# A change to a kernel

A Trainium2 kernel in Tile. Each change is traced through the code before it is run; then its result is given, and at the end why.

## The inputs

From the reference program:

~~~python
kernel_name = 'mk_xattn_seq_d2_seqx_r4_39c4d2'
~~~

The reference program's inputs, by name, type and shape:

~~~text
x: float32 [16, 128, 512]
ctx_2048: float32 [16, 128, 512]
L0_xattn_ln1_w: float32 [512]
L0_xattn_ln1_b: float32 [512]
L0_xattn_ln2_w: float32 [512]
L0_xattn_ln2_b: float32 [512]
L0_xattn_maa_x: float32 [512]
L0_xattn_maa_w1: float32 [512, 160]
L0_xattn_maa_w2: float32 [5, 32, 512]
L0_xattn_maa_stack: float32 [1, 5, 512]
L0_xattn_time_decay: float32 [512]
L0_xattn_td_w1: float32 [512, 64]
L0_xattn_td_w2: float32 [64, 512]
L0_xattn_u: float32 [32, 16, 1]
L0_xattn_Wr: float32 [512, 512]
L0_xattn_Wk: float32 [512, 512]
L0_xattn_Wv: float32 [512, 512]
L0_xattn_Wg: float32 [512, 512]
L0_xattn_Wo: float32 [512, 512]
L0_xattn_gn_w: float32 [512]
L0_xattn_gn_b: float32 [512]
L0_xattn_ffn_maa_k: float32 [512]
L0_xattn_ffn_maa_r: float32 [512]
L0_xattn_Wfk: float32 [512, 512]
L0_xattn_Wfr: float32 [512, 512]
L0_xattn_Wfv: float32 [512, 512]
L1_xattn_Wn: float32 [128, 128]
L1_xattn_bn: float32 [128]
L1_xattn_Wm: float32 [128, 128]
L1_xattn_bm: float32 [128]
L1_xattn_Wl: float32 [128, 128]
L1_xattn_bl: float32 [128]
L1_xattn_Wo: float32 [128, 128]
L1_xattn_bo: float32 [128]
~~~

## The kernel

This version passes the check below.

~~~python
from contextlib import ExitStack, nullcontext
import concourse.bass as bass
import concourse.tile as tile
from concourse import mybir
from concourse._compat import with_exitstack
FP = mybir.dt.float32
FPR = mybir.dt.float32r
I32 = mybir.dt.int32
AF = mybir.ActivationFunctionType
ALU = mybir.AluOpType
AX = mybir.AxisListType
B, L, E, H, S = 16, 128, 512, 32, 16
EPS = 1e-5
(V_LN1W, V_LN1B, V_MAAX, V_TD, V_U, V_GNW, V_GNB, V_LN2W, V_LN2B, V_FMK, V_FMR) = range(11)
NV = 11
n = 2
G = B // n
NT = n * L
PRO = (1, 2, 4, 8, 16)
LEV = (4, 8, 16)
WOFF = {2: 0, 4: 64, 8: 96, 16: 112, 32: 120}
OFF = [0, 1, 2, 3, 4, 4]
ORDER = [3, 4, 2, 1, 0, 5]
DLY = [-0.2, 0.2, 0.0, 0.4, 0.8, 0.4]
EARLY = {0: [0, 1], 1: [2, 3], 2: [4, 5, 6, 7]}
LASTX = 2
@with_exitstack
def rwkv_xattn_kernel(ctx: ExitStack, tc: tile.TileContext, a: dict, out: bass.AP):
    nc = tc.nc
    const = ctx.enter_context(tc.tile_pool(name="const", bufs=1))
    small = ctx.enter_context(tc.tile_pool(name="small", bufs=4))
    ps = ctx.enter_context(tc.tile_pool(name="ps", bufs=1, space=bass.MemoryType.PSUM))
    dr = ctx.enter_context(tc.tile_pool(name="dr", bufs=2, space=bass.MemoryType.DRAM))
    sb = ctx.enter_context(tc.tile_pool(name="sb", bufs=2))
    sb1 = ctx.enter_context(tc.tile_pool(name="sb1", bufs=1))
    xpool = ctx.enter_context(tc.tile_pool(name="xp", bufs=2))
    PSB = dict(bx=2, c=2, pt=1, lv=1, ls=1, la=1)
    def T(tag, g=None, last=None):
        if g == G - 1 and last:
            tag = last
        return dict(tag=tag, bufs=PSB[tag])
    def load(name, shape, dt=FP):
        t = const.tile(shape, dt, name=name)
        nc.sync.dma_start(out=t, in_=a[name])
        return t
    def loadx(g):
        x = xpool.tile([128, n, 512], FP, name="x")
        nc.sync.dma_start(out=x, in_=a["x"][n * g : n * g + n].rearrange("b t e -> t b e"))
        return [x[:, b] for b in range(n)]
    def loadxn(g):
        t = [sb.tile([128, 512], FP, name="xn") for _ in range(n)]
        for b in range(n):
            nc.sync.dma_start(out=t[b], in_=a["x"][n * g + b])
        return t
    x0 = loadxn(0)
    vec = load("vec", [128, NV, 4])
    ident = load("ident", [128, 128])
    st = load("st", [128, 2, 4, B])
    w1 = load("maa_w1", [128, 4, 160])
    LATE = dict(td_w1=[128, 4, 64], td_w2=[128, 512], l1w=[128, 4, 128], l1b=[128, 4], emat=[128, 32], bdm=[128, 8, 16],
                lvm=[128, 3, 16], dgm=[128, 32])
    late = {k: const.tile(v, I32 if k in ("lvm", "dgm") else FP, name=k) for k, v in LATE.items()}
    td1, td2, l1w, l1b, emat, bdm, lvm, dgm = late.values()
    WnT, WmT, Wl, WoT = (l1w[:, i, :] for i in range(4))
    wcT = const.tile([128, 128], FP, name="wcT")
    cb = const.tile([128, 1], FP, name="cb")
    def load_late():
        for k in late:
            nc.sync.dma_start(out=late[k], in_=a[k])
        nc.vector.tensor_scalar(vec[:, V_GNW : V_GNB + 1, :], vec[:, V_GNW : V_GNB + 1, :], 0.5, None, ALU.mult)
        pc = ps.tile([128, 512], FP, name="pc", **T("ls"))
        nc.tensor.matmul(pc[:, 0:128], lhsT=Wl, rhs=WoT, start=True, stop=True)
        nc.tensor.matmul(pc[:, 128:129], lhsT=WoT, rhs=l1b[:, 2:3], start=True, stop=True)
        nc.vector.tensor_copy(wcT, pc[:, 0:128])
        nc.vector.tensor_tensor(cb, pc[:, 128:129], l1b[:, 3:4], ALU.add)
    mhalf = const.tile([128, 1], FP, name="mhalf")
    nc.gpsimd.memset(mhalf, -0.5)
    halft = const.tile([128, 1], FP, name="halft")
    nc.gpsimd.memset(halft, 0.5)
    stk = [const.tile([98, 5, 256], FPR, name=f"sk{i}") for i in range(2)]
    KX = const.tile([128, 4 * n, 8, 64], FP, name="KX")
    VX = const.tile([128, 4, 4, 128], FP, name="VX")
    AM = const.tile([128, n, 32, 32], FP, name="AM")
    PP = const.tile([128, 4, 516], FP, name="PP")
    def clear():
        for sk in stk:
            nc.gpsimd.memset(sk[96:98].bitcast(FP), 1.0)
        nc.gpsimd.memset(PP.rearrange("p a f -> p (a f)"), 0.0)
        nc.gpsimd.memset(KX.rearrange("p a h s -> p (a h s)"), 0.0)
        nc.gpsimd.memset(VX.rearrange("p c q f -> p (c q f)"), 0.0)
        nc.gpsimd.memset(AM.rearrange("p b h s -> p (b h s)"), 0.0)
    D = {}
    def rownorm(dst, xap, tag, how, ssum=None):
        sm = lambda nm, w=1: small.tile([128, w], FP, name=nm, tag=tag + nm)
        rs, nb = sm("rs"), sm("nb")
        lin = lambda o, i, scale, bias: nc.vector.tensor_scalar(o, i, scale, bias, ALU.mult, ALU.add)
        if how == "dve":
            st6, mv = sm("st6", 6), sm("mv", 2)
            nc.vector.bn_stats(st6, xap)
            nc.vector.bn_aggr(mv, st6)
            lin(nb, mv[:, 0:1], -1.0, 0.0)
            lin(rs, mv[:, 1:2], 1.0, EPS)
        else:
            if ssum is None:
                ssum = sm("su")
                nc.scalar.activation(dst, xap, AF.Identity, accum_out=ssum)
            lin(nb, ssum, -1.0 / E, 0.0)
            sq = sm("sq")
            nc.scalar.activation(dst, xap, AF.Square, bias=nb, accum_out=sq)
            lin(rs, sq, 1.0 / E, EPS)
        D["pow"] = nc.gpsimd.tensor_tensor(rs, rs, mhalf[:, 0:1], ALU.pow).ins
        nc.vector.tensor_tensor(nb, nb, rs, ALU.mult)
        nc.scalar.activation(dst, xap, AF.Identity, bias=nb, scale=rs)
    def axpb(dst, x, vi, y):
        for cc in range(4):
            nc.vector.scalar_tensor_tensor(dst[:, cc], x[:, cc], vec[:, vi, cc : cc + 1], y[:, cc], ALU.mult, ALU.add)
    w2s = const.tile([98, 5, 512], FPR, name="w2s")
    def stack_w2():
        a2 = a["maa_w2"].rearrange("p f e -> p (f e)")
        ws = w2s.rearrange("p f e -> p (f e)")
        for i in range(3):
            c = slice(1024 * i, min(1024 * i + 1024, 2560))
            w2 = sb.tile([128, 1024], FP, name="w2", tag="wb")[:, 0 : c.stop - c.start]
            for r in range(3):
                nc.sync.dma_start(out=w2[32 * r : 32 * r + 32], in_=a2[:, c])
            nc.vector.tensor_copy(ws[0:96, c], w2[0:96])
            nc.vector.tensor_tensor(ws[32:64, c], w2[32:64], ws[32:64, c].bitcast(FP), ALU.subtract)
        ms = sb.tile([128, 1024], FP, name="ms", tag="wb")[0:5]
        nc.sync.dma_start(out=ms[:, 0:512], in_=a["maa_stack"].rearrange("p f e -> (p f) e"))
        msh = sb.tile([128, 512], FPR, name="msh", tag="wb")[0:5]
        nc.vector.tensor_copy(msh, ms[:, 0:512])
        msl = sb.tile([128, 512], FPR, name="msl", tag="wc")[0:5]
        nc.vector.tensor_tensor(msl, ms[:, 0:512], msh.bitcast(FP), ALU.subtract)
        msD = dr.tile([2, 5, 512], FP, name="msD", bufs=1)
        nc.sync.dma_start(out=msD[0], in_=msh.bitcast(FP))
        nc.sync.dma_start(out=msD[1], in_=msl.bitcast(FP))
        nc.sync.dma_start(out=w2s[96:98].bitcast(FP), in_=msD)
    wvc = dr.tile([2, 128, 2, 512], FP, name="wvc", bufs=1)
    def center_wv():
        for m2 in range(2):
            wvs = sb.tile([128, 2, 512], FP, name="wvs", tag="wb")
            nc.sync.dma_start(out=wvs, in_=a["Wv"][m2])
            wv = wvs.rearrange("p m (h j) -> p (m h) j", j=16)
            mj = small.tile([128, 64], FP, name="mj", bufs=1)
            nc.vector.tensor_reduce(mj, wv, AX.X, ALU.add)
            nc.vector.tensor_scalar(mj, mj, 1.0 / S, None, ALU.mult)
            nc.vector.tensor_tensor(wv, wv, mj[:, :, None].to_broadcast([128, 64, 16]), ALU.subtract)
            nc.sync.dma_start(out=wvc[m2], in_=wvs)
    JORD = [0, 3, 1, 2, 4]
    def norm_T(xs, sidx, vw, vb, g, xT, how, ssum):
        xn = []
        for b in range(n):
            t = xs[b] if how == "dve" else sb.tile([128, 512], FP, name="xn")
            rownorm(t, xs[b], "ln", how, ssum[b])
            xn.append(t)
        nc.gpsimd.tensor_copy(xT[:, :, :, 0], st[:, sidx, :, n * g : n * g + n])
        for c0 in range(0, 4, 2):
            pt = ps.tile([128, 2, n, 128], FP, name="pt", **T("pt"))
            for c in range(2):
                for b in range(n):
                    nc.tensor.transpose(pt[:, c, b], xn[b][:, 128 * (c0 + c) : 128 * (c0 + c) + 128], ident)
            for c in range(2):
                cc = c0 + c
                nc.scalar.activation(xT[:, cc, :, 1:129], pt[:, c], AF.Identity,
                                     bias=vec[:, vb, cc : cc + 1], scale=vec[:, vw, cc : cc + 1])
    def wpair(nm, m2):
        late = nm in ("Wo", "Wfk", "Wfr", "Wfv")
        t = sb.tile([128, 2, 512], FP, name="wb", tag="wc" if late else "wb", bufs=2)
        nc.sync.dma_start(out=t, in_=wvc[m2] if nm == "Wv" else a[nm][m2])
        return t
    def proj(nm, xm, m2):
        pj = ps.tile([128, 2, NT], FP, name="pj", **T("bx"))
        wb = wpair(nm, m2).rearrange("p m (c f) -> p m c f", c=4)
        for m in range(2):
            for cc in range(4):
                nc.tensor.matmul(pj[:, m], lhsT=wb[:, m, cc, :], rhs=xm[:, cc], start=cc == 0, stop=cc == 3)
        return pj.rearrange("p c (b t) -> p c b t", b=n)
    def stageB(g):
        D.setdefault(g, {})
        yield
        x = x0 if g == 0 else loadxn(g)
        xaT = sb.tile([128, 4, n, 129], FP, name="xaT")
        norm_T(x, 1, V_LN1W, V_LN1B, g, xaT, "dve", (None, None))
        yield
        sx = sb.tile([128, 4, n, 128], FP, name="sx")
        nc.vector.tensor_tensor(sx, xaT[:, :, :, 0:128], xaT[:, :, :, 1:129], ALU.subtract)
        xq = sb1.tile([128, 4, n, 128], FP, name="xq", tag="gt")
        axpb(xq, sx, V_MAAX, xaT[:, :, :, 1:129])
        if g == 0:
            with tc.issue_after(D["pow"]):
                clear()
            stack_w2()
            load_late()
        p1 = ps.tile([128, 2, NT], FP, name="p1", **T("bx"))
        for k, f in enumerate((128, 32)):
            for cc in range(4):
                nc.tensor.matmul(p1[0:f, k], lhsT=w1[:, cc, 128 * k : 128 * k + f], rhs=xq[:, cc], start=cc == 0,
                                 stop=cc == 3)
        hl = sb1.tile([128, 2, 2, NT], FPR, name="thhl", tag="gt")
        th = sb.tile([128, 2, NT], FP, name="th", tag="xn")
        for k, f in enumerate((128, 32)):
            nc.scalar.activation(th[0:f, k], p1[0:f, k], AF.Tanh)
            nc.scalar.copy(hl[0:f, 0, k], th[0:f, k])
            nc.vector.tensor_tensor(hl[0:f, 1, k], th[0:f, k], hl[0:f, 0, k].bitcast(FP), ALU.subtract)
        sk = stk[g % 2]
        for i, f in enumerate(JORD):
            src = slice(32 * (f % 4), 32 * (f % 4) + 32)
            nc.vector.tensor_copy(sk[0:32, f], hl[src, 0, f // 4])
            nc.scalar.copy(sk[32:64, f], hl[src, 0, f // 4])
            (nc.vector.tensor_copy if i % 2 else nc.scalar.copy)(sk[64:96, f], hl[src, 1, f // 4])
        D[g].update(xaT=xaT, sx=sx)
        if g == 0:
            center_wv()
        yield
    def stageB2(g):
        d = D[g]
        xaT, sx, sk = d["xaT"], d["sx"], stk[g % 2]
        mixed = {}
        def mix(j):
            t = mixed.pop(j) if j in mixed else mix_(j)
            i = JORD.index(j)
            if i < 4:
                mixed[JORD[i + 1]] = mix_(JORD[i + 1])
            return t
        def mix_(j):
            xm = sb.tile([128, 4, n, 128], FP, name="xm", tag="xm")
            for c2 in range(2):
                px = ps.tile([128, 2, NT], FP, name="px", **T("bx"))
                for c in range(2):
                    cc = 2 * c2 + c
                    nc.tensor.matmul(px[:, c], lhsT=w2s[:, j, 128 * cc : 128 * cc + 128], rhs=sk[:, j],
                                     start=True, stop=True)
                sl = slice(2 * c2, 2 * c2 + 2)
                nc.vector.tensor_tensor(xm[:, sl], px.rearrange("p c (b t) -> p c b t", b=n), sx[:, sl], ALU.mult)
                nc.vector.tensor_tensor(xm[:, sl], xm[:, sl], xaT[:, sl, :, 1:129], ALU.add)
            return xm
        def do_w():
            xm = mix(1)
            pd = ps.tile([128, L], FP, name="pd", **T("bx"))
            for cc in range(4):
                for b in range(n):
                    nc.tensor.matmul(pd[64 * b : 64 * b + 64], lhsT=td1[:, cc, :], rhs=xm[:, cc, b], start=cc == 0,
                                     stop=cc == 3)
            dt = sb1.tile([128, L], FP, name="dt")
            nc.scalar.activation(dt, pd, AF.Tanh)
            w = sb1.tile([128, 4, n, 128], FP, name="w")
            pw = [ps.tile([128, 4, L], FP, name="pw", **T("bx")) for _ in range(n)]
            for m in range(4):
                for b in range(n):
                    f = slice(64 * b, 64 * b + 64)
                    nc.tensor.matmul(pw[b][:, m], lhsT=td2[f, 128 * m : 128 * m + 128], rhs=dt[f], start=True, stop=True)
            for m in range(4):
                for b in range(n):
                    nc.scalar.activation(w[:, m, b], pw[b][:, m], AF.Exp, bias=vec[:, V_TD, m : m + 1])
            nc.scalar.activation(w, w, AF.Exp, scale=-1.0)
            d["w"] = w
        def chan(nm, j, name):
            xm = mix(j)
            t = sb.tile([128, 4, n, 128], FP, name=name)
            for m2 in range(2):
                nc.scalar.copy(t[:, 2 * m2 : 2 * m2 + 2], proj(nm, xm, m2))
            d[name] = t
        def do_v():
            xm = mix(2)
            wbs = [wpair("Wv", m2) for m2 in range(2)]
            vt = sb.tile([128, n, 512], FP, name="vt")
            for b in range(n):
                pv = ps.tile([128, 512], FP, name="pv", **T("bx"))
                for m in range(4):
                    nc.tensor.matmul(pv, lhsT=xm[:, m, b], rhs=wbs[m // 2][:, m % 2], start=m == 0, stop=m == 3)
                nc.scalar.copy(vt[:, b], pv)
            d["vt"] = vt
            vD = d["vD"] = dr.tile([128, n, 512], FP, name="vD")
            nc.sync.dma_start(out=vD, in_=vt)
        def do_g():
            xm = mix(4)
            gt = sb1.tile([128, 4, n, 128], FP, name="gt", tag="gt")
            for m2 in range(2):
                pj4 = proj("Wg", xm, m2)
                sl = slice(2 * m2, 2 * m2 + 2)
                nc.scalar.activation(gt[:, sl], pj4, AF.Tanh, scale=0.5)
                nc.vector.scalar_tensor_tensor(gt[:, sl], gt[:, sl], 1.0, pj4, ALU.add, ALU.mult)
            gD = dr.tile([128, 4, n, 128], FP, name="gD", bufs=4)
            d["last"] = nc.sync.dma_start(out=gD, in_=gt)
            d["gD"] = gD
        for j in JORD:
            (lambda: chan("Wk", 0, "k"), do_w, do_v, lambda: chan("Wr", 3, "r"), do_g)[j]()
            yield
    def stageR(g):
        d = D[g]
        k, r, w, vt = d["k"], d["r"], d["w"], d["vt"]
        wl = sb1.tile([128, 4 * n, 124], FP, name="wl")
        src = w.rearrange("p c b t -> p (c b) t")
        for m in PRO:
            v = src.rearrange("p a (k s) -> p a k s", s=2)
            dst = wl[:, :, WOFF[2 * m] : WOFF[2 * m] + 64 // m]
            nc.vector.tensor_tensor(dst, v[:, :, :, 0], v[:, :, :, 1], ALU.mult)
            src = dst
        kf, rf = (t.rearrange("p c b t -> p (c b) t") for t in (k, r))
        s0 = sb1.tile([128, n, 4, 16], FP, name="s0")
        nc.sync.dma_start(out=s0.rearrange("p b c j -> p (b c j)"), in_=a["s0"][g])
        sm = small.tile([128, n, 4], FP, name="sm")
        nc.vector.tensor_reduce(sm, s0, AX.X, ALU.add)
        nc.vector.tensor_scalar(sm, sm, 1.0 / S, None, ALU.mult)
        nc.vector.tensor_tensor(s0, s0, sm[:, :, :, None].to_broadcast([128, n, 4, 16]), ALU.subtract)
        dg = PP.rearrange("p a (s q) -> p a s q", s=4)
        four = lambda t, b, o, k: t[:, :, b].rearrange("p a (q s) -> p a s q", s=4)[:, :, o : o + k]
        ru = sb1.tile([128, 4, n, 128], FP, name="ru", tag="at")
        for cc in range(4):
            nc.scalar.activation(ru[:, cc], r[:, cc], AF.Identity, scale=vec[:, V_U, cc : cc + 1])
        def pairs(b):
            tt = lambda o, x, y: nc.vector.tensor_tensor(o, x, y, ALU.mult)
            tt(dg[:, :, :, 0:128:4], four(ru, b, 0, 4), four(k, b, 0, 4))
            tt(dg[:, :, 0:3, 1:129:4], four(r, b, 1, 3), four(k, b, 0, 3))
            kw = sb1.tile([128, 4, 2, 32], FP, name="kw")
            tt(kw, four(k, b, 0, 2), four(w, b, 1, 2))
            tt(dg[:, :, 0:2, 2:129:4], four(r, b, 2, 2), kw)
            tt(kw[:, :, 0], kw[:, :, 0], w[:, :, b, 2:128:4])
            tt(dg[:, :, 0, 3:129:4], r[:, :, b, 3:128:4], kw[:, :, 0])
            pq = ps.tile([128, 512], FP, name="pq", **T("lv"))
            for cc in range(4):
                nc.tensor.matmul(pq[32 * cc : 32 * cc + 32], lhsT=emat, rhs=PP[:, cc, 0:512], start=True, stop=True)
            pc = sb1.tile([128, 512], FP, name="pc4", tag="kt")
            nc.scalar.copy(pc, pq)
            p4 = ps.tile([128, 4, 4, 32], FP, name="p4", **T("pt"))
            for q in range(4):
                nc.tensor.transpose(p4[:, q].rearrange("p c h -> p (c h)"), pc[:, 128 * q : 128 * q + 128], ident)
            for cc in range(4):
                nc.vector.copy_predicated(
                    AM[:, b, 8 * cc : 8 * cc + 8].rearrange("p h (q s) -> p h q s", s=4),
                    dgm.rearrange("p (q s) -> p q s", s=4)[:, None].to_broadcast([128, 8, 8, 4]),
                    p4[:, :, cc, 0:8].rearrange("p s h -> p h s")[:, :, None].to_broadcast([128, 8, 8, 4]))
        def expand(li):
            m = LEV[li]
            ks = sb1.tile([128, 4 * n, 64], FP, name="ks", tag="sq")
            nc.scalar.copy(ks.rearrange("p a (q m) -> p a q m", m=m),
                           kf.rearrange("p a (q s m) -> p a q s m", s=2, m=m)[:, :, :, 0])
            for h in range(8):
                p = slice(16 * h, 16 * h + 16)
                nc.sync.dma_start(out=KX[p, :, h], in_=ks[p])
        def wblock(m, half):
            if m == 1:
                return w.rearrange("p c b (q s) -> p (c b) q s", s=2)[:, :, :, half : half + 1]
            v = wl[:, :, WOFF[m] : WOFF[m] + 128 // m].rearrange("p a (q s) -> p a q s", s=2)[:, :, :, half : half + 1]
            return v if m == 1 else v.to_broadcast([128, 4 * n, 64 // m, m])
        def decay(t, m, half):
            v = t.rearrange("p a (q s m) -> p a q s m", s=2, m=m)[:, :, :, half]
            nc.vector.tensor_tensor(v, v, wblock(m, 1 - half), ALU.mult)
        for b in range(n):
            pairs(b)
            yield
        decay(kf, 1, 0)
        decay(kf, 2, 0)
        expand(0)
        decay(kf, 4, 0)
        decay(rf, 1, 1)
        decay(rf, 2, 1)
        yield
        for li, m in enumerate(LEV):
            pl = []
            for b in range(n):
                t = ps.tile([128, 512], FP, name="pl", **T("lv"))
                for cc in range(4):
                    for c in range(4):
                        cs = slice(32 * c, 32 * c + 32)
                        nc.tensor.matmul(t[cs, 128 * cc : 128 * cc + 128], lhsT=r[:, cc, b, cs],
                                         rhs=KX[:, n * cc + b, :, 16 * c : 16 * c + 16], start=True, stop=True)
                nc.vector.copy_predicated(
                    AM[:, b].rearrange("p h (q s m) -> p h q s m", s=2, m=m)[:, :, :, 0],
                    lvm[:, li].rearrange("p (q m) -> p q m", m=m)[:, None].to_broadcast([128, 32, 16 // m, m]),
                    t.rearrange("p (h q m) -> p h q m", h=32, m=m))
                yield
            decay(rf, m, 1)
            if li < 2:
                expand(li + 1)
                decay(kf, 2 * m, 0)
            yield
        y = sb1.tile([128, n, 512], FP, name="y")
        var = small.tile([128, n, 32], FP, name="var", bufs=2)
        for b in range(n):
            for q in range(4):
                nc.sync.dma_start(out=VX[32 * q : 32 * q + 32, :, q],
                                  in_=d["vD"][:, b, 128 * q : 128 * q + 128].rearrange("(c s) f -> s c f", s=32))
            pk = ps.tile([128, 512], FP, name="pk", **T("pt"))
            for cc in range(4):
                nc.tensor.transpose(pk[:, 128 * cc : 128 * cc + 128], k[:, cc, b], ident)
            kt = sb1.tile([128, 512], FP, name="kt")
            nc.scalar.copy(kt, pk)
            Sx = sb1.tile([128, 4, 4, 8, 16], FP, name="Sx")
            Sc = s0[:, b, :, None, :].to_broadcast([128, 4, 4, 16])
            def spread(c, src):
                o = Sx[:, c].rearrange("p m (a q) j -> p m a (q j)", a=2)
                nc.vector.tensor_tensor(o, src, bdm.rearrange("p (a q) j -> p a (q j)", a=2)[:, None].to_broadcast([128, 4, 2, 64]), ALU.mult)
            nc.vector.tensor_tensor(Sx[:, 0], s0[:, b, :, None, :].to_broadcast([128, 4, 8, 16]),
                                    bdm[:, None].to_broadcast([128, 4, 8, 16]), ALU.mult)
            vb = vt[:, b].rearrange("p (q x j) -> p x q j", q=4, x=8)
            yield
            for c in range(3):
                cs = slice(32 * c, 32 * c + 32)
                pu = ps.tile([128, 4, 4, 16], FP, name="pu", **T("lv"))
                for cc in range(4):
                    for hf in range(2):
                        f = slice(64 * hf, 64 * hf + 64)
                        nc.tensor.matmul(pu[f, cc], lhsT=kt[cs, 128 * cc + 64 * hf : 128 * cc + 64 * hf + 64],
                                         rhs=vb[cs, 2 * cc + hf], start=True, stop=True)
                wc = wl.rearrange("p (c b) s -> p c b s", b=n)[:, :, b, WOFF[32] + c]
                Sn = sb.tile([128, 4, 4, 16], FP, name="Sn")
                nc.vector.tensor_tensor(Sn, Sc, wc[:, :, None, None].to_broadcast([128, 4, 4, 16]), ALU.mult)
                nc.vector.tensor_tensor(Sn, Sn, pu, ALU.add)
                spread(c + 1, Sn.rearrange("p m q j -> p m (q j)")[:, :, None].to_broadcast([128, 4, 2, 64]))
                Sc = Sn
                yield
            at = sb1.tile([128, 8, 128], FP, name="at")
            for x4 in range(2):
                pa = ps.tile([128, 4, 128], FP, name="pa", **T("pt"))
                for x in range(4):
                    nc.tensor.transpose(pa[:, x], AM[:, b, 4 * (4 * x4 + x) : 4 * (4 * x4 + x) + 4].rearrange("p h s -> p (h s)"), ident)
                nc.scalar.copy(at[:, 4 * x4 : 4 * x4 + 4], pa)
            yield
            po = ps.tile([128, 512], FP, name="po", **T("lv"))
            for cc in range(4):
                for c in range(4):
                    cs = slice(32 * c, 32 * c + 32)
                    nc.tensor.matmul(po[cs, 128 * cc : 128 * cc + 128], lhsT=r[:, cc, b, cs],
                                     rhs=Sx[:, c, cc].rearrange("p h j -> p (h j)"), start=True, stop=True)
                for x in (2 * cc, 2 * cc + 1):
                    for c in range(4):
                        cs = slice(32 * c, 32 * c + 32)
                        nc.tensor.matmul(po[cs, 64 * x : 64 * x + 64], lhsT=at[:, x, cs],
                                         rhs=VX[:, c, :, 16 * x : 16 * x + 16], start=False, stop=True,
                                         skip_group_check=True)
            yield
            nc.scalar.copy(y[:, b], po)
            sq = sb1.tile([128, 512], FP, name="sq")
            nc.scalar.activation(sq, y[:, b], AF.Square)
            nc.vector.tensor_reduce(var[:, b], sq.rearrange("p (h j) -> p h j", j=16), AX.X, ALU.add)
            yield
        v, t, rs = (small.tile([128, n, 32], FP, name=q, bufs=2) for q in ("gv", "gt", "gr"))
        nc.vector.tensor_scalar(v, var, 1.0 / S, EPS, ALU.mult, ALU.add)
        nc.vector.tensor_scalar(t.bitcast(I32), v.bitcast(I32), 1, None, ALU.logical_shift_right)
        nc.vector.tensor_scalar(rs.bitcast(I32), t.bitcast(I32), -1, 0x5F3759DF, ALU.mult, ALU.add)
        for _ in range(4):
            nc.vector.tensor_tensor(t, rs, rs, ALU.mult)
            nc.vector.scalar_tensor_tensor(t, t, -0.5, v, ALU.mult, ALU.mult)
            nc.vector.scalar_tensor_tensor(rs, t, 1.5, rs, ALU.add, ALU.mult)
        y4 = y.rearrange("p b (h j) -> p (b h) j", j=16)
        nc.vector.tensor_tensor(y4, y4, rs.rearrange("p b h -> p (b h)")[:, :, None].to_broadcast([128, n * 32, 16]), ALU.mult)
        d["y"] = y
        yield
    def behind(g):
        return tc.issue_after(D[g]["last"].ins) if g < G else nullcontext()
    def stageC(g):
        d = D[g]
        with behind(g + 1):
            x = d["x"] = loadx(g)
            wo = [wpair("Wo", m2) for m2 in range(2)]
        d["ssum"] = [None, None]
        yT = sb1.tile([128, 4, n, 128], FP, name="yT")
        gt = sb1.tile([128, 4, n, 128], FP, name="gt2", tag="xk2")
        nc.sync.dma_start(out=gt, in_=d["gD"])
        for b in range(n):
            pt = ps.tile([128, 4, 128], FP, name="py", **T("pt"))
            for m in range(4):
                nc.tensor.transpose(pt[:, m], d["y"][:, b, 128 * m : 128 * m + 128], ident)
            for m in range(4):
                nc.scalar.activation(yT[:, m, b], pt[:, m], AF.Identity, bias=vec[:, V_GNB, m : m + 1],
                                     scale=vec[:, V_GNW, m : m + 1])
        nc.vector.tensor_tensor(yT, yT, gt, ALU.mult)
        xcT = sb1.tile([128, 4, n, 129], FP, name="xcT")
        sx2 = sb1.tile([128, 4, n, 128], FP, name="sx2")
        xk2 = sb1.tile([128, 4, n, 128], FP, name="xk2")
        def tokmajor(wname, act, use, wbs=None):
            wbs = wbs or [wpair(wname, m2) for m2 in range(2)]
            for b in range(n):
                pt = ps.tile([128, 512], FP, name="ptk", **T("c"))
                for m in range(4):
                    nc.tensor.matmul(pt, lhsT=act[:, m, b], rhs=wbs[m // 2][:, m % 2], start=m == 0, stop=m == 3)
                use(b, pt)
        def add(b, y, nm):
            su = small.tile([128, 1], FP, name=nm)
            nc.vector.scalar_tensor_tensor(x[b], y, 1.0, x[b], ALU.mult, ALU.add, accum_out=su)
            return su
        ssum = [None, None]
        def use_o(b, p):
            ssum[b] = add(b, p, "su2")
        tokmajor("Wo", yT, use_o, wo)
        yield
        norm_T(x, 0, V_LN2W, V_LN2B, g, xcT, "act", ssum)
        xc = xcT[:, :, :, 1:129]
        nc.vector.tensor_tensor(sx2, xcT[:, :, :, 0:128], xc, ALU.subtract)
        axpb(xk2, sx2, V_FMK, xc)
        axpb(sx2, sx2, V_FMR, xc)
        yield
        kk = sb1.tile([128, 4, n, 128], FP, name="kk", tag="yT")
        for m2 in range(2):
            pj = ps.tile([128, 2, NT], FP, name="pj", **T("c"))
            wb = wpair("Wfk", m2).rearrange("p m (c f) -> p m c f", c=4)
            for m in range(2):
                for cc in range(4):
                    nc.tensor.matmul(pj[:, m], lhsT=wb[:, m, cc, :], rhs=xk2[:, cc], start=cc == 0, stop=cc == 3)
            q = kk[:, 2 * m2 : 2 * m2 + 2]
            nc.scalar.activation(q, pj.rearrange("p c (b t) -> p c b t", b=n), AF.Relu)
            nc.scalar.activation(q, q, AF.Square)
        yield
        def use_r(b, p):
            t = sx2[:, :, b]
            nc.scalar.activation(t, p.rearrange("p (c t) -> p c t", c=4), AF.Tanh, scale=0.5)
            nc.scalar.activation(t, t, AF.Identity, scale=0.5, bias=halft)
        tokmajor("Wfr", sx2, use_r)
        yield
        def use_f(b, p):
            r = sx2[:, :, b]
            nc.vector.tensor_tensor(r, r, p.rearrange("p (c t) -> p c t", c=4), ALU.mult)
            xv = x[b].rearrange("p (c t) -> p c t", c=4)
            su = small.tile([128, 1], FP, name="su3")
            nc.vector.scalar_tensor_tensor(xv, r, 1.0, xv, ALU.mult, ALU.add, accum_out=su)
            d["ssum"][b] = su
        tokmajor("Wfv", kk, use_f)
        yield
    def inorm(xap, tag, how, ssum=None, tile_=dict(tag="l1n", bufs=1)):
        xn = sb.tile([128, 512], FP, name="l1n", **tile_)
        rownorm(xn, xap, tag, how, ssum)
        return xn
    def context(g, b):
        i = b % 2
        xs = sb1.tile([128, 512], FP, name="xs", tag=("yT", "xk2")[i])
        nc.sync.dma_start(out=xs, in_=a["ctx"][n * g + b])
        xsn = inorm(xs, "xs", "dve", None, dict(tag="e", bufs=2))
        mv = sb1.tile([128, 1024], FP, name="MVe", tag=("xcT", "sx2")[i])
        pm = ps.tile([128, 512], FP, name="pm", **T("ls"))
        nc.tensor.matmul(pm, lhsT=WmT, rhs=xsn, start=True, stop=True)
        nc.scalar.activation(mv[:, 0:512], pm, AF.Identity, bias=l1b[:, 1:2])
        pV = ps.tile([128, 512], FP, name="pV", **T("la"))
        for sc in range(4):
            sl = slice(128 * sc, 128 * sc + 128)
            nc.tensor.matmul(pV[:, sl], lhsT=xs[:, sl], rhs=wcT, start=True, stop=True)
        nc.scalar.copy(mv[:, 512:1024], pV)
        mvD = dr.tile([128, 1024], FP, name="mvD", bufs=16)
        nc.sync.dma_start(out=mvD, in_=mv)
        D.setdefault(g, {}).setdefault("mvD", []).append(mvD)
    def stageE(gs):
        for g in gs:
            for b in range(n):
                context(g, b)
                yield
    def stageX(g):
        d = D[g]
        d["MV"] = []
        for b in range(n):
            if g == G - 1:
                mv = sb.tile([128, 1024], FP, name="MVl", tag="xm")
            else:
                mv = sb.tile([128, 1024], FP, name="MV")
            with behind(g + 2):
                nc.sync.dma_start(out=mv, in_=d["mvD"][b])
            d["MV"].append(mv)
            yield
    def stageLb(g, b):
        d = D[g]
        xb = d["x"][b]
        mv = d["MV"][b]
        Mm, Vc = mv[:, 0:512], mv[:, 512:1024].rearrange("p (c t) -> p c t", c=4)
        xh = inorm(xb, "xh", "act", d["ssum"][b])
        pn = ps.tile([128, 512], FP, name="pn", **T("ls", g, ("pt", "bx")[b]))
        nc.tensor.matmul(pn, lhsT=WnT, rhs=xh, start=True, stop=True)
        Mn = sb.tile([128, 512], FP, name="Mn")
        nc.scalar.activation(Mn, pn, AF.Identity, bias=l1b[:, 0:1])
        for tt in range(4):
            tsl = slice(128 * tt, 128 * tt + 128)
            pS = ps.tile([128, 512], FP, name="pS", **T("ls", g, ("c", "lv")[b]))
            nc.tensor.matmul(pS, lhsT=Mn[:, tsl], rhs=Mm, start=True, stop=True)
            nm = small.tile([128, 3], FP, name="nm")
            nc.vector.tensor_reduce(nm[:, 0:1], pS, AX.X, ALU.max, negate=True)
            e = sb.tile([128, 512], FP, name="e")
            nc.scalar.activation(e, pS, AF.Exp, bias=nm[:, 0:1], accum_out=nm[:, 1:2])
            nc.vector.reciprocal(nm[:, 2:3], nm[:, 1:2])
            nc.scalar.activation(e, e, AF.Identity, scale=nm[:, 2:3])
            pA = ps.tile([128, 4, 128], FP, name="pA", **T("la", g, ("ls", "la")[b]))
            for sc in range(4):
                nc.tensor.transpose(pA[:, sc], e[:, 128 * sc : 128 * sc + 128], ident)
            AT = sb1.tile([128, 4, 128], FP, name="AT")
            nc.scalar.copy(AT, pA)
            pO = ps.tile([128, 128], FP, name="pO", **T("la", g, ("pt", "bx")[b]))
            for sc in range(4):
                nc.tensor.matmul(pO, lhsT=Vc[:, sc], rhs=AT[:, sc], start=sc == 0, stop=sc == 3)
            nc.vector.scalar_tensor_tensor(xb[:, tsl], pO, cb, xb[:, tsl], ALU.add, ALU.add)
            yield
        nc.sync.dma_start(out=out[n * g + b], in_=xb)
        yield
    def stageL(g):
        gens = [stageLb(g, b) for b in range(n)]
        while gens:
            for q in list(gens):
                try:
                    next(q)
                except StopIteration:
                    gens.remove(q)
            yield
    def interleave(streams):
        live = [[0, cnt, gen, dl, key] for gen, cnt, dl, key in streams]
        while live:
            live.sort(key=lambda s: s[3] + s[0] / s[1])
            s = next(s for s in live if all((q, s[4][1]) in done for q in NEED[s[4][0]]))
            try:
                next(s[2])
                s[0] += 1
            except StopIteration:
                live.remove(s)
                done.add(s[4])
    ST = [(stageB, 3), (stageB2, 5), (stageR, 30), (stageC, 5), (stageL, 6), (stageX, 2)]
    NEED = [(), (0,), (1,), (2,), (3, 5), (), ()]
    done = set()
    def step_of(k, g):
        if k == 5 and g == G - 1:
            return g + LASTX
        return g + OFF[k]
    for step in range(G + max(OFF)):
        streams = []
        for k in ORDER:
            for g in range(G):
                if step_of(k, g) == step:
                    streams.append((ST[k][0](g), ST[k][1], DLY[k], (k, g)))
        if step in EARLY:
            gs = EARLY[step]
            streams.append((stageE(gs), 2 * len(gs), 1, (6, step)))
        interleave(streams)
def _prep(np, inp):
    f = lambda nm: np.asarray(inp[nm])
    def rows(w):
        return w.reshape(4, 128, -1).transpose(1, 0, 2)
    def pairs(w):
        return w.reshape(2, 2, 128, 512).transpose(0, 2, 1, 3)
    def blocks(w):
        return pairs(w.reshape(4, 128, 4, 128).transpose(2, 1, 0, 3).reshape(4, 128, 512))
    L0 = lambda nm: f("L0_xattn_" + nm)
    L1 = lambda nm: f("L1_xattn_" + nm)
    r = {}
    r["x"] = f("x")
    ctx = f("ctx_2048")
    r["ctx"] = ctx
    for nm in ("Wk", "Wr", "Wg", "Wfk"):
        r[nm] = blocks(L0(nm).T)
    r["Wv"] = pairs(L0("Wv").T.reshape(512, 8, 4, 16).transpose(0, 2, 1, 3).reshape(512, 512))
    for nm in ("Wo", "Wfr", "Wfv"):
        r[nm] = pairs(L0(nm).T)
    r["maa_w1"] = rows(L0("maa_w1"))
    r["td_w1"] = rows(L0("td_w1"))
    r["td_w2"] = np.concatenate([L0("td_w2")] * 2)
    r["maa_w2"] = L0("maa_w2").transpose(1, 0, 2)
    r["maa_stack"] = L0("maa_stack").reshape(1, 5, 512)
    vs = [L0("ln1_w"), L0("ln1_b"), L0("maa_x"), L0("time_decay"), L0("u").reshape(512), L0("gn_w"),
          L0("gn_b"), L0("ln2_w"), L0("ln2_b"), L0("ffn_maa_k"), L0("ffn_maa_r")]
    r["vec"] = np.stack(vs).reshape(NV, 4, 128).transpose(2, 0, 1)
    r["st"] = ctx[:, 0:2].reshape(B, 2, 4, 128).transpose(3, 1, 2, 0)
    s0 = ctx[:, 2:18].reshape(G, n, 4, 8, 16, 16)
    r["s0"] = s0.transpose(0, 3, 4, 1, 2, 5).reshape(G, 128, n * 64)
    r["l1w"] = np.stack([L1("Wn").T, L1("Wm").T, L1("Wl"), L1("Wo").T], axis=1)
    r["l1b"] = np.stack([L1("bn"), L1("bm"), L1("bl"), L1("bo")], axis=1)
    r["ident"] = np.eye(128, dtype=np.float32)
    p = np.arange(128)
    r["emat"] = (p[:, None] // 16 == np.arange(32)).astype(np.float32)
    r["bdm"] = np.repeat(r["emat"][:, 0:8, None], 16, 2)
    t = p % 32
    q = np.arange(16)
    lv = []
    for m in LEV:
        s = q // m * 2 * m + q % m
        lv.append((t[:, None] // (2 * m) == s // (2 * m)) & (t[:, None] % (2 * m) >= m))
    r["lvm"] = np.stack(lv, 1).astype(np.int32)
    r["dgm"] = (t[:, None] // 4 == np.arange(32) // 4).astype(np.int32)
    return {k: np.ascontiguousarray(v) for k, v in r.items()}
def kernel(**inputs):
    import numpy as _np
    import concourse.bacc as _bacc
    import concourse.tile as _tile
    from concourse import mybir as _mybir
    from concourse.bass_utils import run_bass_kernel_spmd as _run
    nc = _bacc.Bacc("TRN2", target_bir_lowering=False, num_devices=1, dynamic_dma_scratch_size=1024)
    arrays, args = {}, {}
    for name, v in _prep(_np, inputs).items():
        arrays[f"in_{name}_dram"] = v
        args[name] = nc.dram_tensor(f"in_{name}_dram", v.shape, _mybir.dt.from_np(v.dtype), kind="ExternalInput").ap()
    o = nc.dram_tensor("out_0_dram", (B, L, E), FP, kind="ExternalOutput").ap()
    with _tile.TileContext(nc, schedule_with_timeline_sim=True) as tc:
        rwkv_xattn_kernel(tc, args, o)
    r = _run(nc, [arrays], core_ids=[0])
    return r.results[0]["out_0_dram"]
~~~

## The check

Each version is built for the chip and then run in the instruction-level simulator with its race detector on. The run must end, and the outputs must be finite and agree with the reference within bounds. A version can fail by a data race, a semaphore race, a deadlock, NaN or inf, wrong values, a read of memory that it has not written, or a refusal by the build. The simulator fills memory that was never written with NaN and refuses most reads of bytes that still belong to an earlier tile. Tile gives a tile its slot at its first write; tiles of one tag take their slots in the order in which the code first writes them, while other ready work may be reordered; a deadlock over slots is found when the kernel is built.

## Change 1, to the kernel above

~~~diff
--- before.py
+++ after.py
@@ -19,11 +19,10 @@
 PRO = (1, 2, 4, 8, 16)
 LEV = (4, 8, 16)
 WOFF = {2: 0, 4: 64, 8: 96, 16: 112, 32: 120}
-OFF = [0, 1, 2, 3, 4, 4]
-ORDER = [3, 4, 2, 1, 0, 5]
-DLY = [-0.2, 0.2, 0.0, 0.4, 0.8, 0.4]
-EARLY = {0: [0, 1], 1: [2, 3], 2: [4, 5, 6, 7]}
-LASTX = 2
+B_, B2_, R_, C_, L_, X_, E_ = range(7)
+WHEN = {B_: (0.0, 0.35, 3), B2_: (0.5, 1.0, 5), R_: (1.25, 0.95, 28), C_: (2.35, 0.8, 5), L_: (3.2, 0.8, 6), X_: (3.0, 0.2, 2),
+        E_: (0.3, 0.22, 2)}
+LASTX = 2.0
 @with_exitstack
 def rwkv_xattn_kernel(ctx: ExitStack, tc: tile.TileContext, a: dict, out: bass.AP):
     nc = tc.nc
@@ -166,7 +165,7 @@
     def wpair(nm, m2):
         late = nm in ("Wo", "Wfk", "Wfr", "Wfv")
         t = sb.tile([128, 2, 512], FP, name="wb", tag="wc" if late else "wb", bufs=2)
-        nc.sync.dma_start(out=t, in_=wvc[m2] if nm == "Wv" else a[nm][m2])
+        D["dma"] = nc.sync.dma_start(out=t, in_=wvc[m2] if nm == "Wv" else a[nm][m2]).ins
         return t
     def proj(nm, xm, m2):
         pj = ps.tile([128, 2, NT], FP, name="pj", **T("bx"))
@@ -260,6 +259,7 @@
             for m2 in range(2):
                 nc.scalar.copy(t[:, 2 * m2 : 2 * m2 + 2], proj(nm, xm, m2))
             d[name] = t
+            d["first"] = d.get("first", D["dma"])
         def do_v():
             xm = mix(2)
             wbs = [wpair("Wv", m2) for m2 in range(2)]
@@ -281,14 +281,14 @@
                 nc.scalar.activation(gt[:, sl], pj4, AF.Tanh, scale=0.5)
                 nc.vector.scalar_tensor_tensor(gt[:, sl], gt[:, sl], 1.0, pj4, ALU.add, ALU.mult)
             gD = dr.tile([128, 4, n, 128], FP, name="gD", bufs=4)
-            d["last"] = nc.sync.dma_start(out=gD, in_=gt)
+            nc.sync.dma_start(out=gD, in_=gt)
             d["gD"] = gD
         for j in JORD:
             (lambda: chan("Wk", 0, "k"), do_w, do_v, lambda: chan("Wr", 3, "r"), do_g)[j]()
             yield
     def stageR(g):
         d = D[g]
-        k, r, w, vt = d["k"], d["r"], d["w"], d["vt"]
+        k, r, w = d["k"], d["r"], d["w"]
         wl = sb1.tile([128, 4 * n, 124], FP, name="wl")
         src = w.rearrange("p c b t -> p (c b) t")
         for m in PRO:
@@ -393,7 +393,7 @@
                 nc.vector.tensor_tensor(o, src, bdm.rearrange("p (a q) j -> p a (q j)", a=2)[:, None].to_broadcast([128, 4, 2, 64]), ALU.mult)
             nc.vector.tensor_tensor(Sx[:, 0], s0[:, b, :, None, :].to_broadcast([128, 4, 8, 16]),
                                     bdm[:, None].to_broadcast([128, 4, 8, 16]), ALU.mult)
-            vb = vt[:, b].rearrange("p (q x j) -> p x q j", q=4, x=8)
+            vb = d["vt"][:, b].rearrange("p (q x j) -> p x q j", q=4, x=8)
             yield
             for c in range(3):
                 cs = slice(32 * c, 32 * c + 32)
@@ -448,7 +448,7 @@
         d["y"] = y
         yield
     def behind(g):
-        return tc.issue_after(D[g]["last"].ins) if g < G else nullcontext()
+        return tc.issue_after(D[g]["first"]) if g < G else nullcontext()
     def stageC(g):
         d = D[g]
         with behind(g + 1):
@@ -538,11 +538,10 @@
         mvD = dr.tile([128, 1024], FP, name="mvD", bufs=16)
         nc.sync.dma_start(out=mvD, in_=mv)
         D.setdefault(g, {}).setdefault("mvD", []).append(mvD)
-    def stageE(gs):
-        for g in gs:
-            for b in range(n):
-                context(g, b)
-                yield
+    def stageE(g):
+        for b in range(n):
+            context(g, b)
+            yield
     def stageX(g):
         d = D[g]
         d["MV"] = []
@@ -596,34 +595,37 @@
                 except StopIteration:
                     gens.remove(q)
             yield
-    def interleave(streams):
-        live = [[0, cnt, gen, dl, key] for gen, cnt, dl, key in streams]
-        while live:
-            live.sort(key=lambda s: s[3] + s[0] / s[1])
-            s = next(s for s in live if all((q, s[4][1]) in done for q in NEED[s[4][0]]))
-            try:
-                next(s[2])
-                s[0] += 1
-            except StopIteration:
-                live.remove(s)
-                done.add(s[4])
-    ST = [(stageB, 3), (stageB2, 5), (stageR, 30), (stageC, 5), (stageL, 6), (stageX, 2)]
-    NEED = [(), (0,), (1,), (2,), (3, 5), (), ()]
-    done = set()
-    def step_of(k, g):
-        if k == 5 and g == G - 1:
-            return g + LASTX
-        return g + OFF[k]
-    for step in range(G + max(OFF)):
-        streams = []
-        for k in ORDER:
-            for g in range(G):
-                if step_of(k, g) == step:
-                    streams.append((ST[k][0](g), ST[k][1], DLY[k], (k, g)))
-        if step in EARLY:
-            gs = EARLY[step]
-            streams.append((stageE(gs), 2 * len(gs), 1, (6, step)))
-        interleave(streams)
+    STAGE = {B_: stageB, B2_: stageB2, R_: stageR, C_: stageC, L_: stageL, X_: stageX, E_: stageE}
+    done, ended = {}, set()
+    def ready(k, g, i):
+        got = lambda q, m=None: (q, g) in ended if m is None else (q, g) in ended or done.get((q, g), 0) >= m
+        if k == B2_:
+            return got(B_)
+        if k == R_:
+            return got(B2_, 3) and (i < 10 or got(B2_))
+        if k == C_:
+            return got(R_)
+        if k == L_:
+            return got(C_) and got(X_)
+        if k == X_:
+            return got(E_)
+        return True
+    live = []
+    for k, (at, ln, cnt) in WHEN.items():
+        for g in range(G):
+            t = at + g * ln if k == E_ else g + LASTX if (k, g) == (X_, G - 1) else g + at
+            live.append([t, ln / cnt, k, g, STAGE[k](g)])
+    while live:
+        live.sort(key=lambda q: q[0])
+        q = next(q for q in live if ready(q[2], q[3], done.get((q[2], q[3]), 0)))
+        key = (q[2], q[3])
+        try:
+            next(q[4])
+            q[0] += q[1]
+            done[key] = done.get(key, 0) + 1
+        except StopIteration:
+            live.remove(q)
+            ended.add(key)
 def _prep(np, inp):
     f = lambda nm: np.asarray(inp[nm])
     def rows(w):
~~~

### Trace

1. The diff, hunk by hunk.
 - Constants: `OFF`, `ORDER`, `DLY` and `EARLY` go; `WHEN` gives each stage a start, a length and a count, and `LASTX` becomes 2.0.
 - `wpair`: stores `D["dma"]`, the instruction of the weight load (tags `wb`/`wc`, unchanged).
 - `chan`: sets `d["first"]` once per group.
 - `do_g`: drops `d["last"]`; the store to `gD` stays.
 - `stageR`: `vt` is no longer fetched at the top but at `vb = d["vt"][:, b]...`.
 - `behind`: anchors on `first` instead of `last`.
 - `stageE`: takes one group.
 - Driver: one global time-sorted list with `ready`. It changes trace order, and so can change the order in which a shared tag is claimed. No tile, shape, PSUM bank count or tag size changes.

2. Step times from `q[0] += q[1]`, for group g with G = 8.
 - B: g+0, .117, .233, stop at .35.
 - B2: k at .5, r at .7, w at .9, v at 1.1, g at 1.3, stop at 1.5.
 - R: from 1.25, spacing .0339.
 - C: 2.35, 2.51, 2.67, 2.83, 2.99, stop at 3.15.
 - X: 3.0, 3.1. L: from 3.2, spacing .133.
 - E(g), absolute: .3+.22g, spacing .11. E(0) starts at .3; E(7) runs at 1.84 and 1.95.

3. Does R read a key before it exists? R opens with `k, r, w = d["k"], d["r"], d["w"]`. `ready` wants `got(B2_, 3)`. `JORD = [0, 3, 1, 2, 4]` makes the first three yields follow k, r and do_w, so all three keys are set. The remaining new read is `d["vt"]`, and `d["vD"]` beside it. Yields before them: 2 for pairs, 1, then 3·(2+1) = 9, in total 12. The read happens in the call with i = 12, and `i < 10 or got(B2_)` has required B2 to be ended since i = 10. Both keys exist.

4. R's total is 12 + 2·7 + 1 = 27 yields, against a count of 28 in `WHEN` and 30 before. The count only sets spacing; the end comes from `StopIteration`, at g+1.25+27·.0339 = g+2.17. R(g+1) starts at g+2.25, so two R stages never overlap in the trace. That matters for `po`: it is written in one step with `**T("lv")` (one buffer) and read after a `yield` by `nc.scalar.copy(y[:, b], po)`. The only other user of `lv` is L(7), which starts at 10.2, after R(7) ends at 9.17.

5. Single-buffer tiles that cross steps, where a new order could make a slot cycle.
 - `w`: R(g) reads it in `pairs` (calls 1 and 2), in the `PRO` loop and in `decay(kf, 1, 0)`/`decay(rf, 1, 1)` in call 3, about g+1.32. Later decays use `m` of 2 or more and go to `wl`. `w` of g+1 is first written at g+1.9. Closed.
 - `wl`, `s0`, `kt`, `Sx`: inside R only, closed by step 4.
 - `y`: first written by R(g+1) near g+2.86; C(g) reads y(g) in its first step, g+2.35.
 - Tag `gt`: `xq` and `hl` live inside B's third call, `gt` inside do_g's call. B(g+1) at g+1.233 and do_g(g) at g+1.3 are whole steps and do not interleave.
 - `kk` under tag `yT`: g+2.67 to g+2.99; `yT` of g+1 comes at g+3.35. `sx2` and `xk2` likewise stay inside C(g).

6. Could E's `xs` and `mv`, under tags `yT`, `xk2`, `xcT` and `sx2`, land between a C write and its later read? The last E context runs at 1.95 and C(0) starts at 2.35. C(0) waits for R(0), which can only push it later. All sixteen contexts precede C, and each uses its SBUF tiles within one step. `mvD` has 16 buffers for 16 tiles.

7. Double-buffered tiles.
 - `xaT`, `sx`: written in B(g), last used when mix looks ahead in do_v (for `xaT`) at g+1.1. The g+2 versions come after g+2.1.
 - `k`: last read by the b=1 transposes, about g+1.9; k of g+2 comes at g+2.5. `r`: last read near g+2.1, against g+2.7. `vt` and `vD`: last read near g+2.1, against g+3.1 for g+2.
 - `stk[g % 2]`: rewritten at g+2.233, last read by B2(g) by g+1.3.
 - `x` from xpool: g+2.35 to about g+3.73 in L(g); x of g+2 comes at g+4.35.
 - `MV`: two tiles from g+3.0, last used in L's fourth call at g+3.6; X(g+1) at g+4.0.
 - `Mn`: two per L, and L(g+1) begins at g+4.2 after L(g) stops at g+4.0.
 - `gD`, four buffers: g+1.3 to g+2.35.
 - `su3`, four slots: two tiles from g+2.99, read at g+3.2.

8. `MVl` of X(7) uses tag `xm`, two buffers, at 9.0 and 9.1. If B2(7) were still making `xm`, L(7) would hold the slots and C(7) would be stuck behind them. B2(7) writes its last `xm` at 8.1 and consumes it at 8.3. Closed; E(7) ended near 2.06, so `d["mvD"]` exists.

9. Are the anchors present? C(g) asks `D[g+1]["first"]` at g+2.35; it is set in B2(g+1)'s first call, at g+1.5. X(g) asks `D[g+2]["first"]` at g+3.0; it is set at g+2.5. C(7), X(6) and X(7) get `nullcontext()`. X(7)'s early time does not matter, since 9 is not below 8.
 `D["dma"]` is taken straight after `proj` in the same call, so it is this group's Wk load (m2 = 1), and `setdefault`-like `d.get` keeps it through chan r. It already carries `.ins`, so `behind` rightly drops the attribute. Each anchor is traced earlier than the loads placed behind it, so the edge points forward and makes no cycle.

10. Constants before use at the start. B(0)'s third call at .233 runs `clear()`, `stack_w2()`, `load_late()` and `center_wv()`. E(0) at .3 reads `WmT`, `l1b` and `wcT` after that, and B2(0) at .5 reads `w2s`. `D["pow"]` is set in B(0)'s second call, before `clear()` needs it.

11. Driver mechanics. L needs C and X ended: at g+3.2 X's stop ties with L's start, and `ready` skips L until X is removed. C's stop is at 3.15. Some entry is always ready, because the needs form a chain B, B2, R, C, L and E, X. `StopIteration` from the selecting `next` cannot occur. L's seven calls all run, so every `out` DMA is emitted.

12. Ordering. Removing `last` and moving to `first` loosens only a NoSync hint. Data order through `vD`, `gD`, `mvD` and the SBUF tiles comes from tracked accesses, which give completion waits; the Trainium skill's DMA page requires such a wait when one DMA reads what another wrote, and the loads of `vD` and `gD` are traced after their stores. The po accumulation keeps its order within one step, so its PSUM bits are untouched.

13. Weighing. The arithmetic is unchanged and no cross-step tile is reclaimed before its last traced reader. The riskiest new access is R starting while B2 is unfinished, with `d["vt"]` and `vD` read late; it is closed by `return got(B2_, 3) and (i < 10 or got(B2_))` against a first read at i = 12. Next is single-buffered `w`, closed by about half a time unit. The forecast is a pass, with the remaining risk in scheduler behaviour.

Verdict before the run: it passes the check (chance of passing: 90 in 100).

### Result

The version passed the check. It also gave the right result on a Trainium2 chip.

## Why change 1 passed

A near version read memory that it had not written, or went out of bounds:

~~~text
RuntimeError: Attempt to read data for sbuf tensor wcT_95 (id: 20) accessed memory that's uninitialized
~~~

From that version to this one:

~~~diff
--- before.py
+++ after.py
@@ -22,5 +22,5 @@
 B_, B2_, R_, C_, L_, X_, E_ = range(7)
 WHEN = {B_: (0.0, 0.35, 3), B2_: (0.5, 1.0, 5), R_: (1.25, 0.95, 28), C_: (2.35, 0.8, 5), L_: (3.2, 0.8, 6), X_: (3.0, 0.2, 2),
-        E_: (0.15, 0.25, 2)}
+        E_: (0.3, 0.22, 2)}
 LASTX = 2.0
 @with_exitstack
@@ -614,5 +614,5 @@
     for k, (at, ln, cnt) in WHEN.items():
         for g in range(G):
-            t = g + at if (k, g) != (X_, G - 1) else g + LASTX
+            t = at + g * ln if k == E_ else g + LASTX if (k, g) == (X_, G - 1) else g + at
             live.append([t, ln / cnt, k, g, STAGE[k](g)])
     while live:
~~~

The new driver orders stages only by time and `ready`, and `ready` returns True for `E_` with no need on B. The context stage reads `wcT`, `WmT` and `l1b`, which `load_late()` fills in B(0)'s third call. That call falls at 2·0.35/3, about 0.233. The entry `E_: (0.3, 0.22, 2)` puts E(0)'s first context at 0.3, so the writes are traced first and the reads depend on them.

The near version had `E_: (0.15, 0.25, 2)`. Its first context fell at 0.15, between B(0)'s calls at about 0.117 and 0.233, so `rhs=wcT` was traced before `nc.vector.tensor_copy(wcT, pc[:, 0:128])`. The message names `wcT`. `WmT` had the same fault, but its matmul also waits for the normalised `xsn`, while the `wcT` matmul needs only `xs`; that likely explains which read was caught first. At g = 0 both forms of `t` give `at`, so the start constant alone moves this read.

The rule comes from the code and the message: a tile read traced before its first write gets no dependency on that write. Elsewhere, `got(B2_, 3) and (i < 10 or got(B2_))` covers the late read of `d["vt"]` at i = 12.

The trace in hindsight. Step 10 decided it: it sets `load_late()` at .233 against E(0) at .3, the exact order that the near version lost. Step 13 names another access as riskiest, R starting while B2 is unfinished; that one is closed too.

Step 7 is false in one figure: "`vt` and `vD`: last read near g+2.1". The last `vt` read is at i = 22, about g+2.0, and the last `vD` read at i = 19, about g+1.89; the conclusion against g+3.1 stands.

The run settles the slot doubts of steps 5 to 8 and the anchors of step 9 for this schedule. Step 12 rests partly on how Tile tracks accesses, which is not in the printed code.

To carry over. When stages are placed by start times in one global list, compute the time of the call that fills shared constants and compare it with the first call of every stage that reads them but has no entry in `ready`.
